# A change to a kernel

A Trainium2 kernel in raw Bass. Each change is traced through the code before it is run; then its result is given, and at the end why.

## The inputs

The reference program's inputs, by name, type and shape:

~~~text
x: float32 [6250, 64]
src: int32 [200000]
dst: int32 [200000]
edge_attr_64: float32 [200000, 64]
L0_gnn_Wl: float32 [64, 64]
L0_gnn_Wr: float32 [64, 64]
L0_gnn_att: float32 [1, 4, 16]
L0_gnn_W1: float32 [64, 128]
L0_gnn_b1: float32 [64]
L0_gnn_W2: float32 [64, 64]
L0_gnn_b2: float32 [64]
L1_gnn_W1: float32 [64, 128]
L1_gnn_b1: float32 [128]
L1_gnn_W2: float32 [128, 64]
L1_gnn_b2: float32 [64]
L1_gnn_bn_gamma: float32 [64]
L1_gnn_bn_beta: float32 [64]
~~~

## The kernel

This version passes the check below. Parts that the changes do not touch are left out, as marked.

~~~python
from contextlib import ExitStack
import numpy as np
import concourse.bass as bass
from concourse import mybir
F32 = mybir.dt.float32
BF16 = mybir.dt.bfloat16
I32 = mybir.dt.int32
ALU = mybir.AluOpType
ACT = mybir.ActivationFunctionType
AX = mybir.AxisListType
P = 128
N, E, D = 6250, 200000, 64
HEADS = 4
DH = D // HEADS
SLOPE = 0.2
LN_EPS = 1e-5
BN_EPS = 1e-5
BLOCKS = -(-N // P)
LAST = N - (BLOCKS - 1) * P
EDGE_TILES = 8
EDGE_GROUP = EDGE_TILES * P
EDGE_GROUPS = -(-E // EDGE_GROUP)
FULL_EDGES = (EDGE_GROUPS - 1) * EDGE_GROUP
TAIL_PARTS = (E - FULL_EDGES) // EDGE_TILES
EDGE_COLS = EDGE_GROUPS * EDGE_TILES
FULL_COLS = EDGE_COLS - EDGE_TILES
GROUP_TILES = 4
GROUP = GROUP_TILES * P
LOG_P, LOG_ROW = 7, 12
ROW = 1 << LOG_ROW
SORT_LOG = LOG_P + LOG_ROW
NODE_BITS = 13
NODE_MASK = (1 << NODE_BITS) - 1
KEY_BIT = 1 << (2 * NODE_BITS + 1)
NO_KEY = float(np.array([KEY_BIT | ((1 << 2 * NODE_BITS) - 1)], np.int32).view(np.float32)[0])
CHUNKS = 13
CHUNK_ROWS = 32
GROUPS = 832
assert GROUPS * GROUP >= 2 * E + BLOCKS * (GROUP - 1) and GROUPS * GROUP <= 1 << SORT_LOG
TILES = GROUPS * GROUP_TILES
CHUNK_GROUPS = GROUPS // CHUNKS
CHUNK_TILES = TILES // CHUNKS
ROW_TILES = CHUNK_TILES // CHUNK_ROWS
SCAN = ROW_TILES * P
STEP_GROUPS = 2
STEP_TILES = STEP_GROUPS * GROUP_TILES
STEP = STEP_TILES * P
# ... lines 48 to 53 stand in the diff
BIG = 1e30
ACCW = DH + 1
SHIFT = 16384
def at_least(eng, sem, value):
    if isinstance(value, int) and value <= 0:
        return
    eng.wait_ge(sem, value)
def load_blocks(eng, tile, dram, sem):
    full = (BLOCKS - 1) * P
    eng.dma_start(tile[:, 0:BLOCKS - 1, :], dram[0:full, :].rearrange("(b p) f -> p b f", p=P)).then_inc(sem, 16)
    eng.dma_start(tile[0:LAST, BLOCKS - 1, :], dram[full:N, :]).then_inc(sem, 16)
def store_blocks(eng, dram, tile, sem):
    full = (BLOCKS - 1) * P
    eng.dma_start(dram[0:full, :].rearrange("(b p) f -> p b f", p=P), tile[:, 0:BLOCKS - 1, :]).then_inc(sem, 16)
    eng.dma_start(dram[full:N, :], tile[0:LAST, BLOCKS - 1, :]).then_inc(sem, 16)
class Chain:
    def __init__(self, eng, sem):
        self.eng, self.sem, self.n, self.turns = eng, sem, 0, 0
    def link(self, ins):
        self.n += 1
        ins.then_inc(self.sem, 1)
        self.eng.wait_ge(self.sem, self.turns + self.n)
class Memory:
    pass
def layernorm_steps(m, chain, dve, x, h, square, s_var, s_std, turn):
    chain.link(nc_reduce(dve, m.mean[:, :], x[:, :, :]))
    chain.link(dve.tensor_scalar(m.mean[:, :], m.mean[:, :], 1.0 / D, None, ALU.mult))
    spread = m.mean[:, :].unsqueeze(2).to_broadcast([P, BLOCKS, D])
    chain.link(dve.tensor_tensor(h[:, :, :], x[:, :, :], spread, ALU.subtract))
    chain.link(dve.tensor_tensor(square[:, :, :], h[:, :, :], h[:, :, :], ALU.mult))
    chain.link(nc_reduce(dve, m.var[:, :], square[:, :, :]))
# ... lines 85 to 91 left out
    spread = m.rstd[:, :].unsqueeze(2).to_broadcast([P, BLOCKS, D])
# ... lines 93 to 95 left out
def build(nc, t, out, stop=None):
    with ExitStack() as whole:
        m = Memory()
        m.nc, m.t, m.out = nc, t, out
        def sb(name, shape, dt, ctx=whole):
            return ctx.enter_context(nc.sbuf_tensor(name, shape, dt))
        def sem(name):
            return whole.enter_context(nc.semaphore(name))
        m.sb, m.sem = sb, sem
        m.bank = [whole.enter_context(nc.psum_tensor(f"bank{i}", [P, 512], F32)) for i in range(8)]
        m.gr_table = nc.dram_tensor("gr_table", (N, D), F32).ap()
        m.h2_table = nc.dram_tensor("h2_table", (N, D), F32).ap()
        m.gr_rows = nc.dram_tensor("gr_rows", (STEPS, P, STEP_TILES * D), F32).ap()
        m.place_rows = nc.dram_tensor("place_rows", (SORTED_STEPS, STEP), BF16).ap()
        m.pen_rows = nc.dram_tensor("pen_rows", (SORTED_STEPS, SCAN), BF16).ap()
        m.h = sb("h_sb", [P, BLOCKS, D], F32)
        m.src = sb("src_sb", [P, EDGE_COLS], I32)
        m.dst = sb("dst_sb", [P, EDGE_COLS], I32)
        m.ident = sb("ident", [P, P], F32)
        m.ident_bf = sb("ident_bf", [P, P], BF16)
        m.ones = sb("ones", [P, P], F32)
        m.iota_row = sb("iota_row", [P, P], F32)
        m.iota_node = sb("iota_node", [P, BLOCKS], F32)
        m.att = sb("att_sb", [P, D], F32)
        m.w1t_out = sb("w1t_out", [D, D], F32)
        m.w1t_h = sb("w1t_h", [D, D], F32)
        m.b1_l0 = sb("b1_l0", [D, 1], F32)
        m.w2t = sb("w2t", [D, D], F32)
        m.b2_l0 = sb("b2_l0", [P, D], F32)
        m.w1_l1 = sb("w1_l1", [D, 2 * D], F32)
        m.b1_l1 = sb("b1_l1", [2 * D, 1], F32)
        m.w2_l1 = sb("w2_l1", [2 * D, D], F32)
        m.cols_l1 = sb("cols_l1", [D, 3], F32)
# ... lines 129 to 135 stand in the diff
        m.shift = sb("shift", [1, EDGE_GROUPS], I32)
        m.acc = sb("acc", [P, BLOCKS, HEADS * ACCW], F32)
        layer0, keys_ctx = (whole.enter_context(ExitStack()) for _ in range(2))
        m.gl_parts = sb("gl_parts", [P, BLOCKS, 3 * D], BF16, layer0)
        m.place = sb("place", [P, TILES + PAD], F32, layer0)
        m.row_of = sb("row_of", [P, TILES + PAD], I32, layer0)
        m.keys = [sb("keys0", [P, ROW], F32, keys_ctx), sb("keys1", [P, ROW], F32, keys_ctx)]
        with ExitStack() as ctx:
            prepare(m, ctx)
        if stop == "prepare":
            return m
        with ExitStack() as ctx:
            final = sort(m, ctx)
        if stop == "sort":
            return m
        with ExitStack() as ctx:
            decode(m, ctx, final)
        keys_ctx.close()
        if stop == "decode":
            return m
        with ExitStack() as ctx:
            attention(m, ctx)
        layer0.close()
        if stop == "attention":
            return m
        m.x = sb("x_sb", [P, BLOCKS, D], F32)
        m.agg = sb("agg", [P, BLOCKS, D], F32)
        m.nodes = sb("nodes", [P, BLOCKS * P], F32)
        m.dst_f = sb("dst_f", [P, EDGE_COLS], F32)
        with ExitStack() as ctx:
            attention_nodes(m, ctx)
# ... lines 167 to 173 left out
def prepare(m, ctx):
    nc, t, sb, sem, bank = m.nc, m.t, m.sb, m.sem, m.bank
# ... lines 176 to 186 left out
    room = sb("room", [P, BLOCKS], I32, ctx)
# ... lines 188 to 192 left out
    span_i = sb("span_i", [1, 2, EDGE_GROUPS], I32, ctx)
# ... lines 194 to 196 left out
    iota_group = sb("iota_group", [BLOCKS, GROUPS], F32, ctx)
    past = sb("past", [BLOCKS, GROUPS], F32, ctx)
    ordinal = sb("ordinal", [P, GROUP_TILES], F32, ctx)
    pad_key = sb("pad_key", [P, BLOCKS], I32, ctx)
    unused = sb("unused", [P, BLOCKS, GROUP_TILES], I32, ctx)
# ... lines 202 to 223 left out
    with nc.Block() as block:
# ... lines 225 to 238 left out
        def _(act):
            for dram, tile in (
# ... lines 241 to 243 left out
                (t["L0_gnn_b1"].unsqueeze(1), m.b1_l0[:, :]),
                (t["L0_gnn_b2"].unsqueeze(0).to_broadcast([P, D]), m.b2_l0[:, :]),
                (t["L1_gnn_W1"], m.w1_l1[:, :]), (t["L1_gnn_b1"].unsqueeze(1), m.b1_l1[:, :]),
                (t["L1_gnn_W2"], m.w2_l1[:, :]),
                (t["L1_gnn_b2"].unsqueeze(1), m.cols_l1[:, 0:1]),
                (t["L1_gnn_bn_gamma"].unsqueeze(1), m.cols_l1[:, 1:2]),
                (t["L1_gnn_bn_beta"].unsqueeze(1), m.cols_l1[:, 2:3]),
# ... lines 251 to 254 left out
            for r, (b, n) in enumerate(rounds):
# ... lines 256 to 260 left out
                terms = bank[2 + r % 2][:, 0:n * P].rearrange("p (b w f) -> p b w f", w=2, f=D)
                nc.scalar.copy(gl[:, b:b + n, :], terms[:, :, 0, :])
                nc.scalar.copy(gr[:, b:b + n, :], terms[:, :, 1, :]).then_inc(s_lr, 1)
            act.wait_ge(s_src_f, 1)
            for b in range(VECTOR_COUNTS, BLOCKS):
                at_least(act, s_cnt_act, b - VECTOR_COUNTS)
# ... lines 267 to 269 left out
        def _(pool):
# ... lines 271 to 275 left out
            pool.iota(iota_group[:, :], [[1, GROUPS]], base=0, channel_multiplier=0,
# ... lines 277 to 290 left out
        def _(pe):
# ... lines 292 to 317 left out
            half = GROUPS // 2
# ... lines 319 to 323 left out
        def _(dve):
# ... lines 325 to 340 left out
            for way in range(2):
                a, b = ends_of[way], ends_of[1 - way]
                base = way * EDGE_COLS
                for parts, lo, hi in ((P, 0, FULL_COLS), (TAIL_PARTS, FULL_COLS, EDGE_COLS)):
                    key = m.keys[0][0:parts, base + lo:base + hi].bitcast(I32)
# ... lines 346 to 397 left out
            c.link(dve.tensor_tensor(unused[:, :, :], ordinal[:, :].unsqueeze(1).to_broadcast([P, BLOCKS, GROUP_TILES]),
                                     room_f[:, :].unsqueeze(2).to_broadcast([P, BLOCKS, GROUP_TILES]), ALU.is_ge))
# ... lines 400 to 402 left out
            pads = m.keys[0][:, 2 * EDGE_COLS:2 * EDGE_COLS + BLOCKS * GROUP_TILES].bitcast(I32)
            c.link(dve.tensor_tensor(pads.rearrange("p (b i) -> p b i", i=GROUP_TILES), unused[:, :, :],
                                     pad_key[:, :].unsqueeze(2).to_broadcast([P, BLOCKS, GROUP_TILES]), ALU.bitwise_or))
# ... lines 406 to 409 left out
            half = GROUPS // 2
# ... lines 411 to 413 left out
            dve.memset(m.blk_i[:, GROUPS:], 0)
            c.link(dve.tensor_copy(m.blk_i[:, 0:GROUPS], m.blk_f[:, :]))
def sort(m, ctx):
    nc, sb, sem, bank = m.nc, m.sb, m.sem, m.bank
    bits = sb("bits", [P, LOG_P], I32, ctx)
# ... lines 419 to 430 left out
    with nc.Block() as block:
# ... lines 432 to 435 left out
        def _(dve):
            c = Chain(dve, s_chain)
            at = 0
            def one_pass(distance, at, lo=0, n=ROW):
                va, vb = (m.keys[i][:, lo:lo + n].rearrange("p (a two c) -> p two a c", two=2, c=distance)
                          for i in (at, 1 - at))
                dve.tensor_tensor(vb[:, 0], va[:, 0], va[:, 1], ALU.min)
                c.link(dve.tensor_tensor(vb[:, 1], va[:, 0], va[:, 1], ALU.max))
            def one_pass_by_runs(distance, at, run):
                form = "p (a way b two c) -> p way two a b c"
                sizes = dict(way=2, two=2, b=run // (2 * distance), c=distance)
                va, vb = (m.keys[i][:, :].rearrange(form, **sizes) for i in (at, 1 - at))
# ... lines 448 to 451 left out
            def passes(distances, at, lo, n):
                for i, distance in enumerate(distances):
                    one_pass(distance, (at + i) % 2, lo, n)
# ... lines 455 to 462 left out
            for stage in range(1, LOG_ROW):
                for i in reversed(range(stage)):
                    one_pass_by_runs(1 << i, at, 1 << stage)
                    at = 1 - at
            c.link(dve.tensor_scalar(m.keys[at][:, :], m.keys[at][:, :], turn[:, 0:1], None, ALU.mult))
            within = [1 << i for i in reversed(range(LOG_ROW))]
            for stage in range(LOG_ROW, SORT_LOG + 1):
                which = stage - LOG_ROW
                if stage > LOG_ROW:
                    across = [1 << i for i in reversed(range(which))]
                    for half in range(2):
                        dve.wait_ge(s_moved, ((len(held) - 1) * 2 + half + 1) * banks)
                        passes(across, at, half * HALF, HALF)
                        dve.engine_nop().then_inc(s_ready, 1)
                    at = (at + which) % 2
                    held.append(at)
                    at = 1 - at
                    for k in range(banks):
                        dve.wait_ge(s_moved, (len(held) * 2 - 1) * banks + k + 1)
                        va, vb = (m.keys[i][:, :].rearrange("p (two c) -> p two c", two=2)[:, :, 512 * k:512 * (k + 1)]
                                  for i in (at, 1 - at))
# ... lines 484 to 486 left out
                else:
                    one_pass(within[0], at)
                at = 1 - at
                if stage == SORT_LOG:
                    passes(within[1:], at, 0, ROW)
                    at = (at + LOG_ROW - 1) % 2
                else:
                    passes(within[1:-split], at, 0, ROW)
                    at = (at + LOG_ROW - 1 - split) % 2
                    for half in range(2):
                        passes(within[-split:], at, half * HALF, HALF)
                        done = m.keys[(at + split) % 2][:, half * HALF:(half + 1) * HALF]
                        c.link(dve.tensor_scalar(done, done, turn[:, which + 1:which + 2], None, ALU.mult))
                        dve.engine_nop().then_inc(s_ready, 1)
                    at = (at + split) % 2
                    held.append(at)
                    at = 1 - at
            m.sorted_in = at
# ... lines 505 to 522 left out
def decode(m, ctx, final):
    nc, sb, sem, bank = m.nc, m.sb, m.sem, m.bank
    keys, spare = m.keys[final], m.keys[1 - final]
    seg = sb("seg", [P, ROW], F32, ctx)
    seg_i = sb("seg_i", [P, ROW], I32, ctx)
# ... lines 528 to 530 left out
    before = sb("before", [P, 1], F32, ctx)
# ... lines 532 to 543 left out
    with nc.Block() as block:
# ... lines 545 to 567 left out
        def _(dve):
            c = Chain(dve, s_chain)
            key = keys[:, :].bitcast(I32)
            c.link(dve.memset(before[:, :], -1.0))
            c.link(dve.tensor_single_scalar(seg_i[:, :], key, NODE_MASK, ALU.bitwise_and))
            c.link(dve.tensor_scalar(pad_f[:, :], seg_i[:, :], float(NODE_MASK), None, ALU.is_equal))
            c.link(dve.tensor_scalar(seg_i[:, :], key, NODE_BITS, NODE_MASK, ALU.logical_shift_right, ALU.bitwise_and))
            dve.scalar_tensor_tensor(seg[:, :], seg_i[:, :], 2.0, pad_f[:, :], ALU.mult, ALU.add).then_inc(s_seg, 1)
            c.link(dve.tensor_single_scalar(seg_i[:, :], seg_i[:, :], P - 1, ALU.bitwise_and))
            dve.scalar_tensor_tensor(place_r[:, :], pad_f[:, :], FAR, seg_i[:, :], ALU.mult, ALU.add).then_inc(s_place_r, 1)
            dve.wait_ge(s_seg, 1)
            dve.wait_ge(s_place_r, 1)
            c.link(dve.tensor_tensor(pad_f[:, 1:ROW], seg[:, 1:ROW], seg[:, 0:ROW - 1], ALU.not_equal))
            dve.wait_ge(s_before, 16)
            c.link(dve.tensor_tensor(pad_f[:, 0:1], seg[:, 0:1], before[:, :], ALU.not_equal))
            dve.tensor_scalar(pen_r[:, :], pad_f[:, :], -BIG, None, ALU.mult).then_inc(s_pen_r, 1)
            dve.wait_ge(s_moved, 8)
            dve.wait_ge(s_pen_r, 1)
            key = key_t[:, :].bitcast(I32)
            pad_t, place = seg_i[:, 0:TILES], spare[:, 0:TILES].bitcast(I32)
            c.link(dve.tensor_single_scalar(pad_t, key, NODE_MASK, ALU.bitwise_and))
            c.link(dve.tensor_scalar(m.row_of[:, 0:TILES], pad_t, float(N - 1), None, ALU.min))
            c.link(dve.tensor_scalar(m.place[:, 0:TILES], pad_t, float(NODE_MASK), FAR, ALU.is_equal, ALU.mult))
            c.link(dve.tensor_scalar(place, key, NODE_BITS, P - 1, ALU.logical_shift_right, ALU.bitwise_and))
            c.link(dve.tensor_tensor(m.place[:, 0:TILES], m.place[:, 0:TILES], place, ALU.add))
            dve.memset(m.place[:, TILES:TILES + PAD], 0.0)
            c.link(dve.memset(m.row_of[:, TILES:TILES + PAD], 0))
def attention(m, ctx):
    nc, sb, sem, bank = m.nc, m.sb, m.sem, m.bank
    U = GATHER_SLOTS
    V = 4
    outer = CHUNK_STEPS // U
    SW = STEP_TILES * D
    PAIRS = STEP_TILES * HEADS
    rows = [sb(f"rows{k}", [P, STEP_TILES, D], F32, ctx) for k in range(U)]
# ... lines 603 to 614 stand in the diff
    pen_s = sb("pen_s", [P, SCAN + 1], BF16, ctx)
    fore = sb("fore", [P, SCAN], F32, ctx)
    top = sb("top", [P, SCAN], F32, ctx)
    edge_cols = sb("edge_cols", [P, 4], F32, ctx)
    init = sb("init", [P, 2], F32, ctx)
    least = sb("least", [1, HEADS, CHUNK_ROWS + 1], F32, ctx)
    latest = sb("latest", [1, HEADS, CHUNK_ROWS + 1], F32, ctx)
    ahead = sb("ahead", [1, HEADS, CHUNK_ROWS + 1], F32, ctx)
    link = sb("link", [1, HEADS, CHUNK_ROWS], F32, ctx)
    back = sb("back", [1, HEADS, CHUNK_ROWS], F32, ctx)
    inits = sb("inits", [1, 2, P], F32, ctx)
    same = sb("same", [1, HEADS], F32, ctx)
    newer = sb("newer", [1, HEADS], F32, ctx)
    again = sb("again", [1, HEADS + 1], F32, ctx)
    again_all = sb("again_all", [P, HEADS + 1], F32, ctx)
    is_node = sb("is_node", [P, 1], F32, ctx)
    factor = sb("factor", [P, HEADS], F32, ctx)
    s_staged = sem("s_staged")
    s_pool = sem("s_pool")
    s_sp = sem("s_sp")
    s_gath = [sem(f"s_gath{k}") for k in range(U)]
    s_store = [sem(f"s_store{k}") for k in range(U)]
    s_load = [sem(f"s_load{k}") for k in range(V)]
    s_place = [sem(f"s_place{k}") for k in range(V)]
    s_hot = sem("s_hot")
    s_step = sem("s_step")
    s_z, s_leaky, s_weighed = sem("s_z"), sem("s_leaky"), sem("s_weighed")
    s_score = sem("s_score")
    s_dve_wait = sem("s_dve_wait")
    s_terms = sem("s_terms")
    s_acc = sem("s_acc")
    s_chain = sem("s_att_dve")
    s_pens = sem("s_pens")
    s_sorted = sem("s_sorted")
    s_scores_ps = sem("s_scores_ps")
    s_score_s = sem("s_score_s")
    s_edge, s_edge_ps = sem("s_edge"), sem("s_edge_ps")
    s_inits, s_inits_ps = sem("s_inits"), sem("s_inits_ps")
    s_again_arg, s_again = sem("s_again_arg"), sem("s_again")
    s_arg, s_exp = sem("s_arg"), sem("s_exp")
    s_back_ps = sem("s_back_ps")
    s_weights_act, s_weights_dve = sem("s_weights_act"), sem("s_weights_dve")
    SCAN_LINKS = 24
    HALF = ROW_TILES // 2
    class Part:
        def __init__(self, c):
            known = isinstance(c, int)
            self.c = c
            self.score = not known or c < CHUNKS
            self.sum = not known or c >= 1
    def loop(eng, part, body):
        body(part, part.c * outer, True)
        with eng.Fori(part.c * outer + 1, part.c * outer + outer) as j:
            body(part, j, False)
    def walk(eng, turn):
        for c in range(2):
            turn(Part(c))
# ... lines 672 to 677 stand in the diff
        @block.gpsimd
        def _(pool):
            def body(j):
                for k in range(U):
                    q = U * j + k
                    at_least(pool, s_store[k], j * 16)
                    at_least(pool, s_z, q - U + 1)
                    pool.wait_ge(s_staged, q + 1)
                    pool.sem_inc(s_pool, 1)
                    for g in range(STEP_TILES):
                        pool.indirect_dma_start(rows[k][:, g, :], None, m.gr_table[:, :],
                                                bass.IndirectOffsetOnAxis(stage[k][:, g:g + 1], 0)).then_inc(s_gath[k], 16)
            body(0)
            with pool.Fori(1, CHUNKS * outer) as j:
                body(j)
# ... lines 693 to 698 stand in the diff
                for k in range(U):
                    q, r = U * j + k, U * j + k - CHUNK_STEPS
                    if part.sum:
                        at_least(sp, s_terms, r - V + 1)
                        sp.dma_start(rows2[k % V][:, :, :].rearrange("p g f -> p (g f)"),
# ... lines 704 to 716 stand in the diff
                    for k in range(U):
# ... lines 718 to 732 stand in the diff
                                         m.gl_parts[:, bass.ds(blks[g // GROUP_TILES], 1), part * D:(part + 1) * D
                                                    ].rearrange("p b f -> p (b f)"),
                                         start=part == 0, stop=part == 2)
# ... lines 736 to 745 stand in the diff
            def body(part, j, first):
# ... lines 747 to 755 stand in the diff
                pe.wait_ge(s_sorted, c + 1)
                for g in range(ROW_TILES):
                    last = pe.transpose(bank[6 + g // HALF][:, g % HALF * P:(g % HALF + 1) * P], top[:, g * P:(g + 1) * P],
                                        m.ident[:, :])
                last.then_inc(s_scores_ps, 1)
                pe.wait_ge(s_score_s, 2 * (c + 1))
                pe.wait_ge(s_edge, c + 1)
                for v in range(4):
                    last = pe.transpose(bank[6][0:1, v * P:(v + 1) * P], edge_cols[:, v:v + 1], m.ident[:, :])
                last.then_inc(s_edge_ps, 1)
                if part.sum:
                    pe.wait_ge(s_again, c)
                    pe.wait_ge(s_inits, c + 1)
                    pe.matmul(bank[7][:, 2:3 + HEADS], m.ones[0:1, :], again[:, :], start=True, stop=True)
                else:
                    pe.wait_ge(s_inits, c + 1)
                for v in range(2):
                    last = pe.transpose(bank[7][:, v:v + 1], inits[0:1, v, :], m.ident[0:1, 0:1])
                last.then_inc(s_inits_ps, 1)
                pe.wait_ge(s_exp, c + 1)
                for g in range(ROW_TILES):
# ... lines 777 to 783 stand in the diff
                if part.score:
                    scan(part)
            walk(pe, turn)
        def half_of_weights(i):
            return (weights[:, :, :].rearrange("p (r g) h -> p g h r", g=ROW_TILES)[:, i * HALF:(i + 1) * HALF],
                    bank[6 + i][:, :].rearrange("p (g h r) -> p g h r", g=HALF, h=HEADS))
        @block.scalar
        def _(act):
            def load_pens(c):
                for h in range(HEADS):
                    act.dma_start(pen_s[h * CHUNK_ROWS:(h + 1) * CHUNK_ROWS, 0:SCAN],
                                  m.pen_rows[bass.ds(c * CHUNK_ROWS, CHUNK_ROWS), :]).then_inc(s_pens, 16)
            load_pens(0)
            def turn(part):
                c = part.c
                if not part.score:
                    return
                act.wait_ge(s_score, (c + 1) * CHUNK_STEPS)
                nc.scalar.copy(top[:, :].rearrange("p (g h r) -> p g h r", g=ROW_TILES, h=HEADS),
                               scores[:, :, :].rearrange("p (r g) h -> p g h r", g=ROW_TILES)
                               ).then_inc(s_sorted, 1)
                act.wait_ge(s_scores_ps, c + 1)
                nc.scalar.copy(score_s[:, 0:HALF * P], bank[6][:, :]).then_inc(s_score_s, 1)
                if part.sum:
                    act.wait_ge(s_again_arg, c)
                    nc.scalar.activation(again[:, 0:HEADS], again[:, 0:HEADS], ACT.Exp).then_inc(s_again, 1)
                act.wait_ge(s_arg, c + 1)
                nc.scalar.activation(score_s[:, :], score_s[:, :], ACT.Exp).then_inc(s_exp, 1)
                if not isinstance(c, int) or c + 1 < CHUNKS:
                    load_pens(c + 1)
                act.wait_ge(s_back_ps, c + 1)
                out, in_ = half_of_weights(0)
                nc.scalar.copy(out, in_).then_inc(s_weights_act, 1)
            walk(act, turn)
            act.wait_ge(s_pens, (CHUNKS + 1) * 16 * HEADS)
        @block.vector
        def _(dve):
            chain = Chain(dve, s_chain)
            att = m.att[:, :].unsqueeze(1).to_broadcast([P, STEP_TILES, D])
            places = m.iota_row[:, :].unsqueeze(1).to_broadcast([P, STEP_TILES, P])
            def hot_of(q, slot, place_slot, loads):
                dve.wait_ge(s_place[place_slot], loads)
                dve.tensor_scalar(hot_t[slot][:, :], place_b[place_slot][:, :], m.iota_node[:, 0:1], None, ALU.is_equal
                                  ).then_inc(s_hot, 1)
            def stage_of(k, q):
                return dve.tensor_scalar(stage[k][:, :], m.row_of[:, bass.ds(q * STEP_TILES, STEP_TILES)], 0.0, None,
                                         ALU.add)
            def accumulate(r, slot, i):
# ... lines 832 to 842 stand in the diff
                                                  "a chunk's steps are its tiles")
# ... lines 844 to 878 stand in the diff
                dve.wait_ge(s_pens, (c + 1) * 16 * HEADS)
                dve.tensor_copy(edge_cols[:, 0:1], pen_s[:, 0:1])
                nc_reduce(dve, edge_cols[:, 1:2], pen_s[:, 1:SCAN], ALU.min)
                dve.wait_ge(s_scores_ps, c + 1)
                dve.tensor_copy(score_s[:, HALF * P:], bank[7][:, :]).then_inc(s_score_s, 1)
                dve.wait_ge(s_score_s, 2 * (c + 1))
                chain.link(dve.tensor_tensor_scan(fore[:, :], pen_s[:, 0:SCAN], score_s[:, :], -BIG, ALU.add, ALU.max))
                chain.link(dve.tensor_tensor_scan(top[:, down], pen_s[:, 1:SCAN + 1][:, down], score_s[:, down], -BIG,
                                                  ALU.add, ALU.max))
                dve.tensor_copy(edge_cols[:, 2:3], fore[:, SCAN - 1:SCAN])
                dve.tensor_copy(edge_cols[:, 3:4], top[:, 0:1]).then_inc(s_edge, 1)
                edges = bank[6][0:1, :].rearrange("p (v h r) -> p v h r", v=4, h=HEADS)
                first, others, last_fore, first_back = (edges[:, v] for v in range(4))
                dve.wait_ge(s_edge_ps, c + 1)
                chain.link(dve.tensor_copy(ahead[:, :, 1:], first))
                chain.link(dve.tensor_tensor(least[:, :, 1:], ahead[:, :, 1:], others, ALU.min))
                chain.link(dve.tensor_copy(latest[:, :, 1:], last_fore))
                chain.link(dve.tensor_tensor(link[:, :, 0:CHUNK_ROWS - 1], ahead[:, :, 2:], others[:, :, 0:CHUNK_ROWS - 1],
                                             ALU.add))
                chain.link(dve.tensor_copy(inits[:, 1, :].rearrange("p (h r) -> p h r", h=HEADS)[:, :, 0:CHUNK_ROWS - 1],
                                           ahead[:, :, 2:]))
                chain.link(dve.tensor_scalar(same[:, :], ahead[:, :, 1], 0.0, None, ALU.is_equal))
                chain.link(dve.tensor_tensor_scan(ahead[:, :, :].rearrange("p h r -> p (h r)"),
                                                  least[:, :, :].rearrange("p h r -> p (h r)"),
                                                  latest[:, :, :].rearrange("p h r -> p (h r)"), -BIG, ALU.add, ALU.max))
                chain.link(dve.tensor_tensor_scan(back[:, :, :].rearrange("p h r -> p (h r)")[:, down],
                                                  link[:, :, :].rearrange("p h r -> p (h r)")[:, down],
                                                  bank[6][0:1, 3 * P:4 * P][:, down], -BIG, ALU.add, ALU.max))
                if part.sum:
                    chain.link(dve.tensor_tensor(newer[:, :], latest[:, :, 0], back[:, :, 0], ALU.max))
                    chain.link(dve.tensor_tensor(newer[:, :], latest[:, :, 0], newer[:, :], ALU.subtract))
                    chain.link(dve.tensor_copy(again[:, HEADS:HEADS + 1], m.place[0:1, bass.ds(c * CHUNK_TILES, 1)]))
                    dve.tensor_tensor(again[:, 0:HEADS], newer[:, :], same[:, :], ALU.mult).then_inc(s_again_arg, 1)
                chain.link(dve.tensor_copy(inits[:, 0, :].rearrange("p (h r) -> p h r", h=HEADS), ahead[:, :, 0:CHUNK_ROWS]))
                before = inits[:, 1, :].rearrange("p (h r) -> p h r", h=HEADS)[:, :, 0:CHUNK_ROWS - 1]
                dve.tensor_tensor(before, before, back[:, :, 1:], ALU.add).then_inc(s_inits, 1)
                chain.link(dve.tensor_copy(latest[:, :, 0], ahead[:, :, CHUNK_ROWS]))
                dve.wait_ge(s_inits_ps, c + 1)
                chain.link(dve.tensor_copy(init[:, :], bank[7][:, 0:2]))
                if part.sum:
                    chain.link(dve.tensor_copy(again_all[:, :], bank[7][:, 2:3 + HEADS]))
                chain.link(dve.tensor_tensor_scan(fore[:, :], pen_s[:, 0:SCAN], score_s[:, :], init[:, 0:1], ALU.add, ALU.max))
                chain.link(dve.tensor_tensor_scan(top[:, down], pen_s[:, 1:SCAN + 1][:, down], score_s[:, down], init[:, 1:2],
                                                  ALU.add, ALU.max))
                chain.link(dve.tensor_tensor(top[:, :], top[:, :], fore[:, :], ALU.max))
                dve.tensor_tensor(score_s[:, :], score_s[:, :], top[:, :], ALU.subtract).then_inc(s_arg, 1)
                if part.sum:
                    blk = dve.value_load(m.blk_i[0:1, bass.ds(c * CHUNK_GROUPS, 1)], min_val=0, max_val=BLOCKS - 1)
                    chain.link(dve.tensor_scalar(is_node[:, :], m.iota_node[:, 0:1], again_all[:, HEADS:HEADS + 1], None,
                                                 ALU.is_equal))
                    chain.link(dve.tensor_scalar(factor[:, :], again_all[:, 0:HEADS], -1.0, is_node[:, 0:1], ALU.add,
                                                 ALU.mult))
                    chain.link(dve.tensor_scalar(factor[:, :], factor[:, :], 1.0, None, ALU.add))
                    sums = m.acc[:, bass.ds(blk, 1), :].rearrange("p b (h w) -> p (b h) w", w=ACCW)
                    chain.link(dve.tensor_tensor(sums, sums, factor[:, :].unsqueeze(2).to_broadcast([P, HEADS, ACCW]),
                                                 ALU.mult))
                dve.wait_ge(s_back_ps, c + 1)
                out, in_ = half_of_weights(1)
                dve.tensor_copy(out, in_).then_inc(s_weights_dve, 1)
                dve.wait_ge(s_weights_dve, c + 1)
                dve.wait_ge(s_weights_act, c + 1)
            for k in range(U - 1):
                stage_of(k, k).then_inc(s_staged, 1)
            chain.link(dve.memset(m.acc[:, :, :], 0.0))
            dve.memset(pen_s[:, SCAN:SCAN + 1], 0.0)
            dve.memset(least[:, :, :], -BIG)
# ... lines 945 to 960 stand in the diff
                    if not isinstance(c, int):
                        chain.turns = (c - 2) * SCAN_LINKS
                    scan(part)
                    if part.sum:
                        assert chain.n - before == SCAN_LINKS, chain.n - before
            walk(dve, turn)
def attention_nodes(m, ctx):
    nc, sb, sem, bank = m.nc, m.sb, m.sem, m.bank
    share = sb("share", [P, BLOCKS * HEADS], F32, ctx)
    mixed = sb("mixed", [P, BLOCKS, D], F32, ctx)
    mixed_t = [sb(f"mixed_t{i}", [D, 512], F32, ctx) for i in range(2)]
    normed_t = [sb(f"normed_t{i}", [D, 512], F32, ctx) for i in range(2)]
    hidden_t = [sb(f"hidden_t{i}", [D, 512], F32, ctx) for i in range(2)]
    s_x = sem("s_x_again")
    s_preset = sem("s_x_preset")
    s_layer1 = sem("s_layer1")
    s_chain = sem("s_nodes0_dve")
    s_mixed = sem("s_mixed")
    s_in_ps, s_in = sem("s_in_ps"), sem("s_in")
    s_hid_ps, s_hid = sem("s_hid_ps"), sem("s_hid")
    s_out_ps, s_add = sem("s_out_ps"), sem("s_add")
    s_var, s_std = sem("s_var1"), sem("s_std1")
    s_h2, s_stored = sem("s_h2"), sem("s_h2_stored")
    rounds = [(b, min(4, BLOCKS - b)) for b in range(0, BLOCKS, 4)]
    with nc.Block() as block:
        @block.gpsimd
        def _(pool):
            pool.iota(m.nodes[:, :], [[1, BLOCKS * P]], base=0, channel_multiplier=0,
                      allow_small_or_imprecise_dtypes=True).then_inc(s_layer1, 1)
            pool.memset(m.agg[:, :, :], 0.0).then_inc(s_layer1, 1)
# ... lines 991 to 1058 left out
        def _(dve):
            chain = Chain(dve, s_chain)
            by_head = m.acc[:, :, :].rearrange("p b (h w) -> p (b h) w", w=ACCW)
            dve.memset(m.x[:, BLOCKS - 1, :], 0.0).then_inc(s_preset, 1)
            chain.link(dve.tensor_scalar(share[:, :].unsqueeze(2), by_head[:, :, DH:ACCW], 1e-16, None, ALU.add))
            chain.link(dve.reciprocal(share[:, :], share[:, :]))
            dve.tensor_tensor(mixed[:, :, :].rearrange("p b (h f) -> p (b h) f", f=DH), by_head[:, :, 0:DH],
                              share[:, :].unsqueeze(2).to_broadcast([P, BLOCKS * HEADS, DH]), ALU.mult
                              ).then_inc(s_mixed, 1)
            dve.wait_ge(s_x, 32)
            chain.link(dve.tensor_tensor(m.x[:, :, :], m.x[:, :, :],
                                         m.b2_l0[:, :].unsqueeze(1).to_broadcast([P, BLOCKS, D]), ALU.add))
# ... lines 1071 to 1077 left out
def messages(m, ctx):
    nc, sb, sem, bank = m.nc, m.sb, m.sem, m.bank
# ... lines 1080 to 1083 left out
    stage = [sb(f"edge_stage{k}", [P, EDGE_TILES], I32, ctx) for k in range(U)]
# ... lines 1085 to 1091 left out
    s_hot = sem("s_edge_hot")
# ... lines 1093 to 1104 left out
    with nc.Block() as block:
        @block.gpsimd
        def _(pool):
            def body(i):
                for k in range(U):
                    g = U * i + k
                    at_least(pool, s_first_ps, g - U + 1)
                    at_least(pool, s_done, g - U + 1)
# ... lines 1113 to 1119 left out
        def _(sp):
            full = attrs[0:FULL_EDGES, :].rearrange("(g p t) f -> g p (t f)", p=P, t=EDGE_TILES)
            tail = attrs[FULL_EDGES:E, :].rearrange("(p t) f -> p (t f)", t=EDGE_TILES)
            def body(i):
                for k in range(U):
                    g = U * i + k
                    at_least(sp, s_message, g - U + 1)
# ... lines 1127 to 1133 left out
        def _(pe):
            def body(i):
                for k in range(U):
# ... lines 1137 to 1143 left out
                    with pe.If_lt(pe.to_reg(before), pe.to_reg(end)), pe.Fori(before, end) as r:
                        pe.wait_ge(s_hot, r + 1)
# ... lines 1146 to 1151 left out
        def _(dve):
            def stage_of(k, g):
                return dve.tensor_scalar(stage[k][:, :], m.src[:, bass.ds(g * EDGE_TILES, EDGE_TILES)], 0.0, None, ALU.add)
            def hot_of(out, g, blk):
                to = m.dst_f[:, bass.ds(g * EDGE_TILES, EDGE_TILES)].unsqueeze(2).to_broadcast([P, EDGE_TILES, P])
                return dve.tensor_tensor(out[:, :, :], m.nodes[:, bass.ds(blk * P, P)].unsqueeze(1).to_broadcast(
                    [P, EDGE_TILES, P]), to, ALU.is_equal)
            def add_first(g, k, steps):
                blk = dve.value_load(m.first_of[0:1, bass.ds(g, 1)], min_val=0, max_val=BLOCKS - 1)
                sums = m.agg[:, bass.ds(blk, 1), :].rearrange("p b f -> p (b f)")
                at_least(dve, s_agg, steps + g)
                dve.wait_ge(s_first_ps, g + 1)
                dve.tensor_tensor(sums, sums, bank[k][:, 0:D], ALU.add).then_inc(s_agg, 1)
            def body(i):
                for k in range(U):
                    g = U * i + k
                    if not (isinstance(g, int) and g > EDGE_GROUPS - U):
                        at_least(dve, s_gath[(k - 1) % U], (i + (k > 0)) * 16 * EDGE_TILES)
# ... lines 1170 to 1174 left out
                    hot_of(hot[k % 2], g, blk)
# ... lines 1176 to 1181 left out
                    with dve.If_lt(dve.to_reg(before), dve.to_reg(end)), dve.Fori(before, end) as r:
                        blk = nc.s_assert_within(r + moved - SHIFT, 0, BLOCKS - 1, skip_runtime_bounds_check_because=
                                                 "the steps of a group are blocks of its dst")
                        hot_of(hot_more, g, blk).then_inc(s_hot, 1)
                        at_least(dve, s_agg, r + g)
                        dve.wait_ge(s_sum_ps, r + 1)
                        sums = m.agg[:, bass.ds(blk, 1), :].rearrange("p b f -> p (b f)")
                        dve.tensor_tensor(sums, sums, bank[2][:, 0:D], ALU.add).then_inc(s_agg, 1)
# ... lines 1190 to 1195 left out
    nc, sb, sem, bank = m.nc, m.sb, m.sem, m.bank
# ... lines 1197 to 1211 left out
    part = sb("part_sums", [D, len(rounds)], F32, ctx)
# ... lines 1213 to 1328 left out
~~~

## The check

Each version is built for the chip and then run in the instruction-level simulator with its race detector on. The run must end, and the outputs must be finite and agree with the reference within bounds. A version can fail by a data race, a semaphore race, a deadlock, NaN or inf, wrong values, a read of memory that it has not written, or a refusal by the build. The simulator fills memory that was never written with NaN and refuses most reads of bytes that still belong to an earlier tile.

## Change 1, to the kernel above

~~~diff
--- before.py
+++ after.py
@@ -48,6 +48,7 @@
 STEPS = GROUPS // STEP_GROUPS
 CHUNK_STEPS = STEPS // CHUNKS
 GATHER_SLOTS = 8
+LAG = 2
 PAD = GATHER_SLOTS * STEP_TILES
 SORTED_STEPS = (1 << SORT_LOG) // STEP
 FAR = 8192.0
@@ -129,7 +130,7 @@
         m.mean = sb("mean", [P, BLOCKS], F32)
         m.var = sb("var", [P, BLOCKS], F32)
         m.rstd = sb("rstd", [P, BLOCKS], F32)
-        m.blk_i = sb("blk_i", [1, GROUPS + 2 * STEP_GROUPS], I32)
+        m.blk_i = sb("blk_i", [1, GROUPS + LAG * STEP_GROUPS], I32)
         m.blk_f = sb("blk_f", [1, GROUPS], F32)
         m.step_of = sb("step_of", [1, EDGE_GROUPS + 1], I32)
         m.first_of = sb("first_of", [1, EDGE_GROUPS], I32)
@@ -603,12 +604,12 @@
     rows2 = [sb(f"rows_again{k}", [P, STEP_TILES, D], F32, ctx) for k in range(V)]
     stage = [sb(f"stage{k}", [P, STEP_TILES], I32, ctx) for k in range(U)]
     place_b = [sb(f"place_b{k}", [P, STEP], BF16, ctx) for k in range(V)]
-    hot_t = [sb(f"hot_t{k}", [P, STEP], BF16, ctx) for k in range(2)]
-    hot2 = [sb(f"hot_sum{k}", [P, STEP_TILES, P], F32, ctx) for k in range(2)]
+    hot_t = [sb(f"hot_t{k}", [P, STEP], BF16, ctx) for k in range(LAG)]
+    hot2 = [sb(f"hot_sum{k}", [P, STEP_TILES, P], F32, ctx) for k in range(LAG)]
     z = sb("z", [P, STEP_TILES, D], F32, ctx)
     leaky = sb("leaky", [P, STEP_TILES, D], F32, ctx)
     weighed = sb("weighed", [P, STEP_TILES, D], F32, ctx)
-    terms = [sb(f"terms{k}", [P, PAIRS, ACCW], F32, ctx) for k in range(2)]
+    terms = [sb(f"terms{k}", [P, PAIRS, ACCW], F32, ctx) for k in range(LAG)]
     scores = sb("scores", [P, CHUNK_TILES, HEADS], F32, ctx)
     weights = sb("weights", [P, CHUNK_TILES, HEADS], F32, ctx)
     score_s = sb("score_s", [P, SCAN], F32, ctx)
@@ -672,6 +673,8 @@
         with eng.Fori(2, CHUNKS) as c:
             turn(Part(c))
         turn(Part(CHUNKS))
+    def sums_of(slot, i):
+        return bank[4 + slot][:, i * HEADS * ACCW:(i + 1) * HEADS * ACCW]
     def place_loads(j, k):
         return (j * (U // V) + k // V + 1) * 16
     with nc.Block() as block:
@@ -693,6 +696,7 @@
         @block.sync
         def _(sp):
             def load_place(q, slot):
+                at_least(sp, s_hot, q - V + 1)
                 sp.dma_start(place_b[slot][:, :], m.place_rows[bass.ds(q, 1), :].to_broadcast([P, STEP])
                              ).then_inc(s_place[slot], 16)
             def body(part, j, first):
@@ -704,13 +708,12 @@
                                      m.gr_rows[bass.ds(r, 1), :, :].rearrange("q p f -> p (q f)")
                                      ).then_inc(s_load[k % V], 16)
                     if part.score:
-                        sp.wait_ge(s_hot, q + 1)
-                        load_place(q + V, k % V)
+                        load_place(q + LAG + 2, (k + LAG + 2) % V)
                         sp.wait_ge(s_gath[k], (j + 1) * 16 * STEP_TILES)
                         sp.dma_start(m.gr_rows[bass.ds(q, 1), :, :].rearrange("q p f -> p (q f)"),
                                      rows[k][:, :, :].rearrange("p g f -> p (g f)")).then_inc(s_store[k], 16)
-            for q in range(V):
-                load_place(q, q)
+            for q in range(LAG + 2):
+                load_place(q, q % V)
             def turn(part):
                 loop(sp, part, body)
                 if part.score:
@@ -718,15 +721,15 @@
                         sp.wait_ge(s_store[k], (part.c * outer + outer) * 16)
                     sp.sem_inc(s_sp, 1)
             walk(sp, turn)
-            for q in range(V):
-                sp.wait_ge(s_place[q], (STEPS // V + 1) * 16)
+            for q in range(STEPS + LAG + 2 - V, STEPS + LAG + 2):
+                sp.wait_ge(s_place[q % V], (q // V + 1) * 16)
         @block.tensor
         def _(pe):
             def left(q, slot):
                 blks = [pe.value_load(m.blk_i[0:1, bass.ds(q * STEP_GROUPS + i, 1)], min_val=0, max_val=BLOCKS - 1)
                         for i in range(STEP_GROUPS)]
                 pe.wait_ge(s_hot, q + 1)
-                at_least(pe, s_z, q - 1)
+                at_least(pe, s_z, q - LAG + 1)
                 for g in range(STEP_TILES):
                     for part in range(3):
                         last = pe.matmul(bank[slot][:, g * D:(g + 1) * D], hot_t[slot][:, g * P:(g + 1) * P],
@@ -736,10 +739,10 @@
                 return last
             def scatter(r, slot):
                 pe.wait_ge(s_terms, r + 1)
-                at_least(pe, s_acc, STEP_GROUPS * (r - 1))
+                at_least(pe, s_acc, STEP_GROUPS * (r - LAG + 1))
                 for i in range(STEP_GROUPS):
                     for g in range(i * GROUP_TILES, (i + 1) * GROUP_TILES):
-                        last = pe.matmul(bank[2 + 2 * slot + i][:, 0:HEADS * ACCW], hot2[slot][:, g, :],
+                        last = pe.matmul(sums_of(slot, i), hot2[slot][:, g, :],
                                          terms[slot][:, g * HEADS:(g + 1) * HEADS, :].rearrange("p h w -> p (h w)"),
                                          start=g % GROUP_TILES == 0, stop=g % GROUP_TILES == GROUP_TILES - 1)
                 return last
@@ -747,9 +750,9 @@
                 for k in range(U):
                     q = U * j + k
                     if part.score:
-                        last = left(q + 2, k % 2)
+                        last = left(q + LAG, k % LAG)
                     if part.sum:
-                        last = scatter(q - CHUNK_STEPS, k % 2)
+                        last = scatter(q - CHUNK_STEPS, k % LAG)
                     last.then_inc(s_step, 1)
             def scan(part):
                 c = part.c
@@ -777,7 +780,7 @@
                     last = pe.transpose(bank[6 + g // HALF][:, g % HALF * P:(g % HALF + 1) * P],
                                         score_s[:, g * P:(g + 1) * P], m.ident[:, :])
                 last.then_inc(s_back_ps, 1)
-            for q in range(2):
+            for q in range(LAG):
                 left(q, q).then_inc(s_step, 1)
             def turn(part):
                 loop(pe, part, body)
@@ -832,11 +835,11 @@
                 blk = dve.value_load(m.blk_i[0:1, bass.ds(r * STEP_GROUPS + i, 1)], min_val=0, max_val=BLOCKS - 1)
                 sums = m.acc[:, bass.ds(blk, 1), :].rearrange("p b w -> p (b w)")
                 at_least(dve, s_acc, STEP_GROUPS * r + i)
-                dve.tensor_tensor(sums, sums, bank[2 + 2 * slot + i][:, 0:HEADS * ACCW], ALU.add).then_inc(s_acc, 1)
+                dve.tensor_tensor(sums, sums, sums_of(slot, i), ALU.add).then_inc(s_acc, 1)
             def body(part, j, first):
                 for k in range(U):
                     q, r = U * j + k, U * j + k - CHUNK_STEPS
-                    add = part.sum and not (first and k < 2)
+                    add = part.sum and not (first and k < LAG)
                     tile = q * STEP_TILES - part.c * CHUNK_TILES
                     if not isinstance(tile, int):
                         tile = nc.s_assert_within(tile, 0, CHUNK_TILES - STEP_TILES, skip_runtime_bounds_check_because=
@@ -844,35 +847,35 @@
                     dve.wait_ge(s_step, q + 1)
                     if part.score:
                         dve.wait_ge(s_gath[k], (j + 1) * 16 * STEP_TILES)
-                        dve.tensor_tensor(z[:, :, :], bank[k % 2][:, 0:SW].rearrange("p (g f) -> p g f", f=D),
+                        dve.tensor_tensor(z[:, :, :], bank[k % LAG][:, 0:SW].rearrange("p (g f) -> p g f", f=D),
                                           rows[k][:, :, :], ALU.add).then_inc(s_z, 1)
-                        hot_of(q + 2, k % 2, (k + 2) % V, place_loads(j, k + 2))
+                        hot_of(q + LAG, k % LAG, (k + LAG) % V, place_loads(j, k + LAG))
                         dve.wait_ge(s_z, q + 1)
                         dve.scalar_tensor_tensor(leaky[:, :, :], z[:, :, :], SLOPE, z[:, :, :], ALU.mult,
                                                  ALU.max).then_inc(s_leaky, 1)
                     if part.sum:
                         at = m.place[:, bass.ds(r * STEP_TILES, STEP_TILES)].unsqueeze(2).to_broadcast([P, STEP_TILES, P])
-                        dve.tensor_tensor(hot2[k % 2][:, :, :], places, at, ALU.is_equal)
+                        dve.tensor_tensor(hot2[k % LAG][:, :, :], places, at, ALU.is_equal)
                         weight = weights[:, bass.ds(tile, STEP_TILES), :].rearrange("p g h -> p (g h)")
                         dve.wait_ge(s_load[k % V], place_loads(j - outer, k))
-                        dve.tensor_tensor(terms[k % 2][:, :, 0:DH],
+                        dve.tensor_tensor(terms[k % LAG][:, :, 0:DH],
                                           rows2[k % V][:, :, :].rearrange("p g (h f) -> p (g h) f", f=DH),
                                           weight.unsqueeze(2).to_broadcast([P, PAIRS, DH]), ALU.mult)
-                        dve.tensor_copy(terms[k % 2][:, :, DH:ACCW], weight.unsqueeze(2)).then_inc(s_terms, 1)
+                        dve.tensor_copy(terms[k % LAG][:, :, DH:ACCW], weight.unsqueeze(2)).then_inc(s_terms, 1)
                     if part.score:
                         dve.wait_ge(s_leaky, q + 1)
                         dve.tensor_tensor(weighed[:, :, :], leaky[:, :, :], att, ALU.mult).then_inc(s_weighed, 1)
                         at_least(dve, s_gath[(k - 1) % U], (j + (k > 0)) * 16 * STEP_TILES)
                         stage_of((k - 1) % U, q + U - 1).then_inc(s_staged, 1)
                     if add:
-                        accumulate(r - 2, k % 2, 0)
+                        accumulate(r - LAG, k % LAG, 0)
                     if part.score:
                         dve.wait_ge(s_weighed, q + 1)
                         dve.sem_inc(s_dve_wait, 1)
                         nc_reduce(dve, scores[:, bass.ds(tile, STEP_TILES), :].rearrange("p g h -> p (g h)"),
                                   weighed[:, :, :].rearrange("p g (h f) -> p (g h) f", f=DH)).then_inc(s_score, 1)
                     if add:
-                        accumulate(r - 2, k % 2, 1)
+                        accumulate(r - LAG, k % LAG, 1)
             def scan(part):
                 c = part.c
                 down = slice(None, None, -1)
@@ -945,16 +948,16 @@
             dve.memset(latest[:, :, :], -BIG)
             dve.memset(link[:, :, :], -BIG)
             chain.link(dve.memset(inits[:, :, :], -BIG))
-            for q in range(2):
-                hot_of(q, q, q, 16)
+            for q in range(LAG):
+                hot_of(q, q, q % V, (q // V + 1) * 16)
             def turn(part):
                 c = part.c
                 loop(dve, part, body)
                 if part.sum:
-                    for i in range(2):
+                    for i in range(LAG):
                         dve.wait_ge(s_step, c * CHUNK_STEPS + CHUNK_STEPS + i + 1)
                         for g in range(STEP_GROUPS):
-                            accumulate((c - 1) * CHUNK_STEPS + CHUNK_STEPS - 2 + i, i, g)
+                            accumulate((c - 1) * CHUNK_STEPS + CHUNK_STEPS - LAG + i, i, g)
                     dve.wait_ge(s_acc, c * CHUNK_GROUPS)
                 if part.score:
                     before = chain.n
~~~

### Trace

1. The hunks in order.
   - `LAG = 2` is a new constant.
   - `m.blk_i` is sized with `LAG * STEP_GROUPS`.
   - `hot_t`, `hot2` and `terms` take `range(LAG)` slots.
   - `sums_of(slot, i)` is new: bank `4 + slot`, columns `i * 68` to `(i + 1) * 68`.
   - `load_place` gains `at_least(sp, s_hot, q - V + 1)`. The body loses `sp.wait_ge(s_hot, q + 1)` and loads `q + LAG + 2` into slot `(k + LAG + 2) % V`. The opening loads and closing waits on `s_place` are rewritten.
   - PE `left` and `scatter` take LAG in their waits, and `scatter` writes `sums_of`.
   - PE body and prologue slots become `k % LAG`, `q + LAG` and `range(LAG)`.
   - DVE `accumulate` reads `sums_of`. The DVE body, prologue and epilogue replace 2 by LAG.

2. Constants. GROUPS = 832 and STEP_GROUPS = 2, so STEPS = 416. CHUNKS = 13 gives CHUNK_STEPS = 32. U = 8, outer = 4, V = 4. TILES = 3328, CHUNK_TILES = 256, ROW_TILES = 8, HALF = 4. HEADS * ACCW = 4 * 17 = 68. With LAG = 2 the slot counts of `hot_t`, `hot2` and `terms` remain 2, and `blk_i` keeps 832 + 4 entries. No SBUF growth occurs.

3. Place loads. Does moving the `s_hot` wait open a reuse of `place_b`? At body step q the call is `load_place(q + 4, (k + 4) % 4)`, whose wait is `q + 4 - 4 + 1 = q + 1`. At q = 0 it waits for `s_hot` >= 1, then writes slot 0, which `hot_of(0, ...)` has read. At q = 100 (k = 4) it waits for 101 and writes slot 0; step 100 used slot 0. At q = 415 it waits for 416 and writes slot 3 with row 419. `place_rows` has SORTED_STEPS = 524288 / 1024 = 512 rows, so 419 is inside. The wait is issued by SP ahead of the DMA, and it names the completion of the reading DVE instruction through `.then_inc(s_hot, 1)`. The removed wait is thus replaced by one of equal value at the same place.

4. The opening loads run q = 0..3 with wait values -3..0, all ints, and `at_least` returns for `value <= 0`. Each goes to its own slot. Could SP stall on `s_hot` while DVE needs a later load? DVE does `hot_of(0)` and `hot_of(1)` on the opening loads, so `s_hot` reaches 2. DVE body 0 then runs `hot_of(2, ...)` on slot 2, also already loaded. SP body 0 needs only 1. In general SP body q needs `s_hot` q + 1, which DVE gives in body q - 2. No cycle forms.

5. Place load counts. `hot_of(q + 2, k % 2, (k + 2) % 4, place_loads(j, k + 2))`: at j = 0, k = 0 this is (0 * 2 + 2 // 4 + 1) * 16 = 16 on slot 2. At k = 2 it is hot_of(4) on slot 0, value (0 + 1 + 1) * 16 = 32, the second load of slot 0. At k = 7 it is step 9, slot 1, value (0 + 2 + 1) * 16 = 48, the third load. Could two loads of one slot be in flight on one semaphore? The next load of a slot waits for the `s_hot` of its reader, and that reader waited for the full count of the previous load. The prologue gives `hot_of(0, 0, 0, 16)` and `hot_of(1, 1, 1, 16)`. The closing waits take q = 416..419: slots 0..3, each (104 + 1) * 16 = 1680. Each slot gets 420 / 4 = 105 loads, so the count agrees.

6. PE `left`. The wait `q - LAG + 1` is q - 1. For q = 2, `s_z` >= 1 means DVE has read bank 0 of step 0. `left(q + 2, k % 2)` writes bank 0 or 1, full width 8 * 64 = 512 columns. Its `blk_i` reads reach index 417 * 2 + 1 = 835 of 836; the tail is written by the memset from GROUPS on. `hot_t[slot]` is rewritten by `hot_of(q + 2)` after DVE waited for `s_step` >= q + 1, which follows the `left(q)` that read it.

7. The real alteration: two sums of a step now share one bank. Slot 0 uses bank 4, columns 0:68 and 68:136; slot 1 uses bank 5. Column 136 of 512 fits, and byte 272 is a multiple of 4. Does the start flag of i = 1 destroy the i = 0 sum? `for i` encloses `for g`, so the four matmuls of i = 0 (g = 0..3, start at 0, stop at 3) all issue before g = 4 starts the second group. PSUM — Partial Sum Buffer in the Trainium skill says the first matmul's flag clears bits over the 2 KiB bank, and leaves the data. After g = 3 nothing accumulates onto columns 0:68 until the next step's own start, so the cleared bits are harmless. The i = 1 columns were cleared by their own g = 4 start and then accumulate for g = 5..7 with no start between. The groups are never open together.

8. Would the read of i = 0 columns, with bits cleared by i = 1, be refused? `left` packs eight groups in bank `slot`, each with `start=part == 0`, and DVE reads all 512 columns into `z`. The same skill page keeps such data readable by VectorE. Reading finished columns after a neighbour's start is therefore sound.

9. Collision across engines. With both halves in one bank, is DVE reading half 0 while PE writes half 1? `s_step` is incremented only by the last matmul of the step, which follows both halves; the skill states that MATMULs complete in program order. After the two prologue increments, PE body q brings `s_step` to q + 3, so the DVE wait for q + 1 covers body q - 2, hence `scatter(r - 2)`. DVE then reads bank `4 + k % 2` for r - 2. PE may meanwhile be in `scatter(r - 1)`, in the other bank.

10. Can `scatter(r)` enter that bank early? It waits for `s_acc` >= 2 * (r - 1). Accumulates of r - 2 raise `s_acc` to 2(r - 2) + 2 = 2(r - 1), so both halves have been read. For r = 0 and 1 the values are -2 and 0; where r is an int `at_least` returns, and chunk 1 comes from `Part(1)` in `range(2)`. Within the chunk-1 `Fori`, r is symbolic but starts at 8, so values are positive. Progress: `scatter(r)` needs `s_terms` r + 1 and DVE body q's accumulates, which need only `s_step` q + 1. No cycle closes.

11. Chunk ends. In chunk c the epilogue waits for `32c + 32 + i + 1`. At c = 1, i = 0: 65, reached by PE body q = 62, r = 30. It accumulates step (0) + 32 - 2 = 30, slot 0, bank 4, while PE may write step 31 into bank 5. At i = 1: 66, step 31, bank 5. `s_acc` becomes 64 = c * 64. At c = 13 the last value is 13 * 32 + 34 - 2 + 0 = 448 for i = 0's wait 449 less one; stated directly, the waits are 449 and 450.

12. Correction of that last line: 13 * 32 + 32 = 448, so the waits are 449 and 450, and PE total increments are 2 + 14 * 32 = 450. The epilogue is met. The body skip `first and k < LAG` leaves out k = 0, 1 only, matching the two epilogue steps.

13. Other users of banks 4 and 5: the scan uses `bank[6]` and `bank[7]`, `left` uses 0 and 1. Banks 2 and 3 fall idle. `terms` and `hot2` slot reuse at DVE body q follows `s_step` >= q + 1, thus after `scatter(r - 2)` read them. `terms` is still written over all 17 columns: 0:DH and DH:ACCW.

14. Weighing. Every LAG substitution reproduces its old number, and the place-load wait has the same value. The riskiest new access is DVE's read of `sums_of(slot, 0)` from a bank shared with the second group. It is closed by `last.then_inc(s_step, 1)` before the read, by `at_least(pe, s_acc, STEP_GROUPS * (r - LAG + 1))` after it, and by the sequential groups in `scatter`. The forecast is that the version passes.

Verdict before the run: it passes the check (chance of passing: 96 in 100).

### Result

The version passed the check.

## Why change 1 passed

A near version failed with a data race:

~~~text
PsumBankConflict: PSUM bank conflict (core 0): DVE READ(bank6) and the earlier PE WRITE(bank6) both use PSUM bank 6, partitions 0-31, and nothing orders them: the earlier instruction is PE instruction #2501 and engine DVE is only synchronized with PE instructions through #2465.
Prior Instruction I-7260 :  PE Matmult out=[dt.float32@bank6_set+384:[[512, 128], [1, 128]]] in=[dt.float32@ident_set:[[128, 128], [1, 128]], dt.float32@top_set+384:[[1024, 128], [1, 128]]] start_tensor_calc=True stop_tensor_calc=True is_transpose=True tile_size=(128, 128) tile_position=(0, 0) 
[cut]
~~~

From that version to this one:

~~~diff
--- before.py
+++ after.py
@@ -49,5 +49,5 @@
 CHUNK_STEPS = STEPS // CHUNKS
 GATHER_SLOTS = 8
-LAG = 4
+LAG = 2
 PAD = GATHER_SLOTS * STEP_TILES
 SORTED_STEPS = (1 << SORT_LOG) // STEP
~~~

With `LAG = 2`, `sums_of(slot, i)` returns only `bank[4]` and `bank[5]`, since slots are `k % LAG`. `left` writes `bank[0]` and `bank[1]`, and `scan` owns `bank[6]` and `bank[7]`. The place most easily broken is the end of a chunk. PE runs `scan` straight after its loop, while DVE's epilogue still accumulates the last LAG steps. PE's first transposes there, those of `top`, wait for `s_sorted`, which follows `s_score`; they do not wait for those epilogue reads. Only the later ones wait for DVE work issued after those reads, through `s_score_s` and `s_edge`.

The near version differs in one line, `LAG = 4`. Slots 2 and 3 then give `bank[6]` and `bank[7]`. Its message names PE I-7260, an `is_transpose=True` from `top_set+384` into `bank6_set+384`. That is the `g = 3` transpose of `scan`. The message gives the DVE side only as a read of bank 6 and does not print its instruction; likely it is an epilogue `accumulate` of slot 2. DVE is synchronized with PE only through #2465, before #2501.

The rule is in the message and in the Trainium skill's PSUM page: two engines on one bank and quadrant need an order. Inside the sum banks, order comes from `dve.wait_ge(s_step, q + 1)` and `at_least(pe, s_acc, STEP_GROUPS * (r - LAG + 1))`. Sharing a bank between i = 0 and i = 1 holds because `for i` encloses `for g`.

On a chip. No chip run of this version is shown, and a pass in the simulator leaves that open.

The trace in hindsight. The forecast was right. Step 13 decides the bank map: sums in 4 and 5, scan in 6 and 7. Step 11 places the epilogue reads in banks 4 and 5, which completes it, though the trace did not set those reads against the transposes of `scan`. Step 10 is false at "accumulates, which need only `s_step` q + 1". They also wait on `at_least(dve, s_acc, STEP_GROUPS * r + i)` and stand behind the body's waits on `s_gath`, `s_load` and `s_leaky`. Step 11's 448 for c = 13 was put right in step 12: the waits are 449 and 450, against 2 + 14 * 32 = 450 increments. The pass settles for the simulator the two groups in one bank and the moved `s_hot` wait.

To carry over. When a slot count also selects PSUM banks, list the banks for every slot and compare them with those of the next phase, including reads that one engine still drains after another has moved on.
